# A change to a kernel

A Trainium2 kernel in Tile. Each change is traced through the code before it is run; then its result is given, and at the end why.

## The inputs

The reference program's inputs, by name, type and shape:

~~~text
L0_attn_X: float32 [1, 1024, 256]
L0_attn_ln_w: float32 [256]
L0_attn_ln_b: float32 [256]
L0_attn_W_in: float32 [256, 768]
L0_attn_W_out: float32 [256, 256]
L0_ffn_Wg: float32 [8, 256, 256]
L0_ffn_Wu: float32 [8, 256, 256]
L0_ffn_Wd: float32 [8, 256, 256]
L0_ffn_Ga: float32 [2, 256, 64]
L0_ffn_Gb: float32 [2, 64, 256]
L0_ffn_Ua: float32 [2, 256, 64]
L0_ffn_Ub: float32 [2, 64, 256]
L0_ffn_Da: float32 [2, 256, 64]
L0_ffn_Db: float32 [2, 64, 256]
L0_ffn_Wr: float32 [256, 8]
L0_ffn_temperature: float32 [1]
L1_attn_Wq: float32 [256, 2048]
L1_attn_Wk: float32 [256, 2048]
L1_attn_Wv: float32 [256, 2048]
L1_attn_Wb: float32 [256, 16]
L1_attn_bb: float32 [16]
L1_attn_Wg: float32 [256, 2048]
L1_attn_Wo: float32 [2048, 256]
L1_attn_qconv_w: float32 [2048, 4]
L1_attn_qconv_b: float32 [2048]
L1_attn_kconv_w: float32 [2048, 4]
L1_attn_kconv_b: float32 [2048]
L1_attn_qn_w: float32 [128]
L1_attn_qn_b: float32 [128]
L1_attn_kn_w: float32 [128]
L1_attn_kn_b: float32 [128]
L1_ffn_gate_weight: float32 [16, 256]
L1_ffn_gate_up_weights: float32 [16, 352, 256]
L1_ffn_down_weights: float32 [16, 256, 176]
L1_ffn_shared_gate_up: float32 [704, 256]
L1_ffn_shared_down: float32 [256, 352]
~~~

## The kernel

This version passes the check below. Parts that the changes do not touch are left out, as marked.

~~~python
import math
from contextlib import ExitStack
import concourse.bass as bass
import concourse.tile as tile
from concourse import mybir
from concourse.masks import make_identity
from concourse._compat import with_exitstack
F32 = mybir.dt.float32
AF = mybir.ActivationFunctionType
ALU = mybir.AluOpType
AX = mybir.AxisListType
PSUM = bass.MemoryType.PSUM
P = 128
T = 1024
TT = T // P
HALF = 512
D = 256
KC = D // P
EPS = 1e-5
H = 16
DH = 16
SLOT = 32
ROT = DH // 2
# ... lines 24 to 35 left out
C_LNW, C_LNB, C_QCW, C_KCW, C_QCB, C_KCB, C_QNW, C_QNB, C_KNW, C_KNB, C_ALL = (
    0, 2, 4, 68, 132, 148, 164, 165, 166, 167, 168,
)
class Net:
    def __init__(self, ctx, tc, a, out):
        self.tc, self.nc, self.a, self.out = tc, tc.nc, a, out
        nc = self.nc
        self.const = ctx.enter_context(tc.tile_pool(name="const", bufs=1))
        self.keep = ctx.enter_context(tc.tile_pool(name="keep", bufs=1))
        self.wpool = ctx.enter_context(tc.tile_pool(name="wts", bufs=2))
        self.small = ctx.enter_context(tc.tile_pool(name="small", bufs=4))
        self.row = ctx.enter_context(tc.tile_pool(name="row", bufs=3))
        self.dram = ctx.enter_context(tc.tile_pool(name="dram", bufs=1, space=bass.MemoryType.DRAM))
        self.x = self.keep.tile([P, TT, D], F32, name="x")
        self.acc = self.keep.tile([P, TT, D], F32, name="acc")
        self.hT = self.keep.tile([P, KC, T], F32, name="hT")
        xin = a["x"].rearrange("(t p) d -> p t d", p=P)
        def load_x(i):
            nc.sync.dma_start(out=self.x[:, 2 * i : 2 * i + 2, :], in_=xin[:, 2 * i : 2 * i + 2, :])
        self.load_x = load_x
        self.cp = self.const.tile([P, C_ALL], F32, name="cp")
        load_x(0)
        load_x(1)
        nc.sync.dma_start(out=self.cp, in_=a["cpack"])
        self.ident = self.const.tile([P, P], F32, name="ident")
        make_identity(nc, self.ident)
# ... lines 62 to 77 stand in the diff
                nc.sync.dma_start(out=self.rope, in_=a["rope"].rearrange("(t p) j c -> p t j c", p=P))
                self.low = aw.tile([NL * R0, 6, D], F32, name="low")
                self.attention0()
            self.experts0()
        self.attention1()
        self.experts1()
    def load_first(self, after):
        nc, a = self.nc, self.a
        nc.gpsimd.tensor_copy(self.x[:, 4:8, 0:1], after.unsqueeze(1).to_broadcast([P, 4, 1]))
        nc.gpsimd.tensor_copy(self.w_out[:, 0, 0:1], after)
# ... lines 88 to 90 left out
        for _ in range(2):
            self.load_next(after)
        nc.gpsimd.tensor_copy(self.low[:, :, 0:1], after.unsqueeze(1).to_broadcast([P, 6, 1]))
        names = ("e0_gaT", "e0_gb", "e0_uaT", "e0_ub", "e0_daT", "e0_db")
        for i, name in enumerate(names):
            nc.sync.dma_start(out=self.low[:, i, :], in_=a[name].rearrange("e r f -> (e r) f"))
    def load_next(self, after=None):
# ... lines 98 to 101 left out
        w = self.wpool.tile([P, 3 * FG1 * D], F32, tag="w", name=f"w_{kind}_{g}")
# ... lines 103 to 107 left out
        if kind == "l0f":
            n = 2 * KC * F0
            views = []
            if after is not None:
                nc.gpsimd.tensor_copy(w[:, 0 : 3 * n : n], after.to_broadcast([P, 3]))
            for i, name in enumerate(("e0_wg", "e0_wu", "e0_wd")):
                v = put(i * n, n, 2 * KC, F0)
                src = a[name][2 * g : 2 * g + 2].rearrange("e (k p) f -> p (e k) f", p=P)
                nc.sync.dma_start(out=v, in_=src)
                views.append(v)
        elif kind == "l1a":
# ... lines 119 to 121 left out
            for i, name in enumerate(("wq", "wk", "wv", "wg")):
                v = put(i * n, n, KC, cols)
                src = a[name][:, g * cols : (g + 1) * cols].rearrange("(k p) f -> p k f", p=P)
                nc.sync.dma_start(out=v, in_=src)
                views.append(v)
            v = put(4 * n, HG * D, HG, D)
            src = a["wo"][g * cols : (g + 1) * cols, :].rearrange("(h p) d -> p h d", p=P)
            nc.sync.dma_start(out=v, in_=src)
            views.append(v)
        else:
            lo, cols = L1F[g]
            views = []
            for i, name in enumerate(("e1_gT", "e1_uT")):
                v = put(i * FG1 * D, KC * cols, KC, cols)
                src = a[name][:, lo : lo + cols].rearrange("(k p) f -> p k f", p=P)
                nc.sync.dma_start(out=v, in_=src)
                views.append(v)
            v = put(2 * FG1 * D, FG1 * D, FG1, D)
            full, rest = divmod(cols, P)
            src = a["e1_dT"][lo : lo + full * P, :].rearrange("(f p) d -> p f d", p=P)
            nc.sync.dma_start(out=v[:, 0:full, :], in_=src)
# ... lines 143 to 146 left out
    def scales(self, srcs):
        nc = self.nc
        n = len(srcs)
        mv = self.small.tile([P, n, 2], F32, tag="mv", name="mv")
        for i, src in enumerate(srcs):
            st = self.small.tile([P, 6], F32, tag="st", name="st")
            nc.vector.bn_stats(st, src)
            nc.vector.bn_aggr(mv[:, i, :], st)
        ve, rs, nb = (self.small.tile([P, n], F32, tag=t, name=t) for t in ("ve", "rs", "nb"))
        nc.vector.tensor_scalar(ve, mv[:, :, 1], EPS, None, ALU.add)
        nc.gpsimd.tensor_tensor(rs, ve, self.nhalf[:, 0:n], ALU.pow)
        nc.vector.scalar_tensor_tensor(nb, mv[:, :, 0], -1.0, rs, ALU.mult, ALU.mult)
# ... lines 159 to 204 stand in the diff
        for i in range(2):
            for k in range(KC):
                nc.tensor.transpose(pt[:, k, i, :], h[:, i, k * P : (k + 1) * P], self.ident)
        nc.scalar.copy(
# ... lines 209 to 231 stand in the diff
            if step is not None:
                step(ps)
            n -= 1
    def turn_out(self, ps, tts):
        nc = self.nc
        rs, nb = self.scales([self.acc[:, tt, :] for tt in tts])
        outv = self.out.rearrange("(t p) d -> p t d", p=P)
        for i, tt in enumerate(tts):
            x, acc = self.x[:, tt, :], self.acc[:, tt, :]
            nc.scalar.activation(
                acc, acc, AF.Identity, scale=rs[:, i : i + 1], bias=nb[:, i : i + 1]
            )
            nc.vector.tensor_tensor(x, x, acc, ALU.add)
            nc.sync.dma_start(out=outv[:, tt, :], in_=x)
    def merged(self, ps):
        nc = self.nc
        views = self.loaded[0]
        for e in range(NL):
            r = slice(e * R0, (e + 1) * R0)
            for i in range(3):
                pl = ps.tile([P, KC, D], F32, tag="b1", name="pl")
# ... lines 253 to 258 left out
                nc.vector.tensor_tensor(w, w, pl, ALU.add)
                yield
    def normed0(self, tts):
        nc = self.nc
        n = len(tts)
        mv = self.mv0[:, tts[0] : tts[0] + n, :]
        for i, tt in enumerate(tts):
            st = self.small.tile([P, 6], F32, tag="st", name="st")
            nc.vector.bn_stats(st, self.x[:, tt, :])
            nc.vector.bn_aggr(mv[:, i, :], st)
        ve, rsx = (self.small.tile([P, n], F32, tag=t, name=t) for t in ("ve0", "rsx0"))
        nc.vector.tensor_scalar(ve, mv[:, :, 1], 1.0 + EPS, EPS * EPS, ALU.mult, ALU.add)
        nc.gpsimd.tensor_tensor(rsx, ve, self.nhalf[:, 0:n], ALU.pow)
        xns = []
        for i, tt in enumerate(tts):
            xn = self.row.tile([P, D], F32, tag="h", bufs=6, name="xn")
            nc.vector.tensor_scalar(
                xn, self.x[:, tt, :], mv[:, i, 0:1], rsx[:, i : i + 1], ALU.subtract, ALU.mult
# ... lines 277 to 279 left out
    def normed_by_channel(self, tt, xn, ps):
        nc = self.nc
        pt = ps.tile([P, KC, P], F32, tag="b1", name="pt")
        for k in range(KC):
            nc.tensor.transpose(pt[:, k, :], xn[:, k * P : (k + 1) * P], self.ident)
        for k in range(KC):
            nc.scalar.activation(
                self.hT[:, k, tt * P : (tt + 1) * P], pt[:, k, :], AF.Identity,
                scale=self.cp[:, C_LNW + k : C_LNW + k + 1],
                bias=self.cp[:, C_LNB + k : C_LNB + k + 1],
            )
    def project0(self, tt, ps, qk, va, rotate):
        nc = self.nc
        pq = ps.tile([P, 2 * D], F32, tag="b1", name="pq")
        pv = ps.tile([P, D], F32, tag="b1", name="pv")
        for p, lo, hi in ((pq, 0, 2 * D), (pv, 2 * D, 3 * D)):
# ... lines 296 to 300 left out
        src = pq.rearrange("p (h c) -> p h c", h=2 * H)
        dst = qk[:, tt, :, :, :].rearrange("p j h c -> p (j h) c")
        ra = self.row.tile([P, 2 * H, ROT], F32, tag="ra", bufs=2, name="ra")
        rb = self.row.tile([P, 2 * H, ROT], F32, tag="rb", bufs=2, name="rb")
        cos = self.rope[:, tt, 0, :].unsqueeze(1).to_broadcast([P, 2 * H, ROT])
        sh = [P, 2 * H, ROT // 2]
        sin = self.rope[:, tt, 1, 0 : ROT // 2].unsqueeze(1).to_broadcast(sh)
        nsin = self.rope[:, tt, 2, 0 : ROT // 2].unsqueeze(1).to_broadcast(sh)
        turn = src[:, :, 0:ROT]
        if rotate is not nc.vector:
            turn = self.row.tile([P, 2 * H, ROT], F32, tag="rc", bufs=2, name="rc")
            nc.scalar.copy(turn, src[:, :, 0:ROT])
        rotate.tensor_tensor(ra, turn, cos, ALU.mult)
        rotate.tensor_tensor(rb[:, :, 0:ROT:2], turn[:, :, 1:ROT:2], nsin, ALU.mult)
        rotate.tensor_tensor(rb[:, :, 1:ROT:2], turn[:, :, 0:ROT:2], sin, ALU.mult)
        nc.scalar.copy(dst[:, :, ROT:DH], src[:, :, ROT:DH])
        nc.scalar.copy(va[:, tt, :, 0:DH], pv.rearrange("p (h c) -> p h c", h=H))
        nc.gpsimd.tensor_tensor(dst[:, :, 0:ROT], ra, rb, ALU.add)
    def attention0(self):
        nc, tc = self.nc, self.tc
        G = P // SLOT
# ... lines 322 to 332 stand in the diff
            kT = big.tile([P, NG, T], F32, name="kT")
            for tt in range(TT):
                nc.any.memset(qk[:, tt, :, :, DH:SLOT], 0.0)
                nc.any.memset(qk[:, tt, 1, :, DH : DH + 1], 1.0)
                nc.any.memset(va[:, tt, :, DH:SLOT], 0.0)
                nc.any.memset(va[:, tt, :, DH : DH + 1], 1.0)
            def turned(dst, g, j, hf):
                pt = ps.tile([P, QT, P], F32, tag="b1", name="pt")
                for i in range(QT):
                    s = qk[:, hf * QT + i, j, g * G : (g + 1) * G, :].rearrange("p h c -> p (h c)")
                    nc.tensor.transpose(pt[:, i, :], s, self.ident)
                nc.scalar.copy(dst, pt.rearrange("p a b -> p (a b)"))
# ... lines 345 to 351 left out
            def unsigned(n):
                qh, g = steps[n]
                raws[n] = qkp.tile([P, HALF], F32, tag="qT", bufs=2, name=f"qT_{qh}_{g}")
                turned(raws[n], g, 0, qh)
            def signed(n):
                qh, g = steps[n]
                ready[qh, g] = qkp.tile([P, HALF], F32, tag="qTm", name=f"qTm_{qh}_{g}")
                turned(ready[qh, g], g, 0, qh)
            def largest(first):
                turned(kT[:, 0, half(0)], 0, 1, 0)
                unsigned(0)
                order = [(kh, tt, pair) for kh in range(2) for tt in range(QT) for pair in range(G // 2)]
                for n, (qh, g) in enumerate(steps):
                    raw = raws.pop(n)
                    pm = self.small.tile([P, QT, G, 2], F32, tag="pm", bufs=2, name="pm")
                    for s, (kh, tt, pair) in enumerate(order):
                        if n == 0 and s == len(order) // 2:
                            turned(kT[:, 0, half(1)], 0, 1, 1)
                        scs = [ps.tile([P, HALF], F32, tag="b1", name="sc") for _ in range(2)]
                        for i, sc in enumerate(scs):
                            r = rows(2 * pair + i)
# ... lines 373 to 376 left out
                        for i, sc in enumerate(scs):
                            nc.vector.tensor_reduce(
                                pm[:, tt, 2 * pair + i, kh : kh + 1], sc, AX.X, ALU.max
                            )
                        if s % 2 == 1:
                            next(first, None)
                        then = None
                        if n > 0 and s == 1:
                            then = lambda n=n: signed(n - 1)
                        if n + 1 < len(steps):
                            nqh, ng = steps[n + 1]
                            if nqh == 0 and s in (9, 11) and (n, s) != (0, 9):
                                then = lambda ng=ng, kh=(s - 9) // 2: turned(kT[:, ng, half(kh)], ng, 1, kh)
                            if s == 13 and n > 0:
                                then = lambda n=n: unsigned(n + 1)
                        if s == len(order) - 1:
                            nc.vector.tensor_reduce(
                                qk[:, qh * QT : (qh + 1) * QT, 0, g * G : (g + 1) * G, DH : DH + 1],
                                pm, AX.X, ALU.max, negate=True,
                            )
                            if n == len(steps) - 1:
                                then = lambda n=n: signed(n)
# ... lines 399 to 411 left out
            def attend(qh, g, alone):
                qm = ready.pop((qh, g))
                po = []
                def summed(st, pe):
                    def do(c):
                        if st == 0:
                            po.append(pso.tile([P, HALF], F32, tag="po", name="po"))
                        for j in range(G):
                            nc.tensor.matmul(
                                po[0][rows(j), c], va[:, st, g * G + j, :], pe[j // 2][:, j % 2, c],
                                start=(st == 0), stop=(st == TT - 1 and c.stop == HALF),
                            )
                        if st == TT - 1 and c.stop == HALF:
                            nc.scalar.copy(oT[:, g, half(qh)], po[0])
                    if st == 0:
                        sums.extend([(None, None), (do, slice(0, HALF))])
                    else:
                        sums.extend((do, slice(i * HALF // 2, (i + 1) * HALF // 2)) for i in range(2))
                def score(sc, st, j):
                    nc.tensor.matmul(
                        sc, kT[rows(j), g, st * P : (st + 1) * P], qm[rows(j), :],
                        start=True, stop=True,
                    )
                scale = 1.0 / math.sqrt(DH)
                for st in range(TT):
                    pe = {}
                    pairs = list(reversed(range(G // 2)))
                    if alone():
                        scs = []
                        for pair in pairs:
                            pe[pair] = pp.tile([P, 2, HALF], F32, tag="pe", name="pe")
                            for i in range(2):
                                scs.append((pair, i, ps.tile([P, HALF], F32, tag="b1", name="sc")))
                                score(scs[-1][2], st, 2 * pair + i)
                        for pair, i, sc in scs:
                            nc.scalar.activation(pe[pair][:, i, :], sc, AF.Exp, scale=scale)
                        gather(len(sums))
                        summed(st, pe)
# ... lines 450 to 452 left out
                    for pair in pairs:
                        pe[pair] = pp.tile([P, 2, HALF], F32, tag="pe", name="pe")
                        for i in range(2):
                            sc = ps.tile([P, HALF], F32, tag="b1", name="sc")
                            score(sc, st, 2 * pair + i)
                            nc.scalar.activation(pe[pair][:, i, :], sc, AF.Exp, scale=scale)
# ... lines 459 to 462 left out
                        if pair == pairs[-1]:
                            summed(st, pe)
                        yield False
            def finished_slowly():
                for _ in range(6):
                    yield
                for tp in range(QT // 2):
                    cx = self.row.tile([P, 2, H, DH], F32, tag="h2", name="cx")
                    for i in range(2):
                        tt = 2 * tp + i
                        by_token(tt, cx[:, i, :, :], ps)
                        yield
                        yield
                    cT = by_channel(cx, ps)
                    yield
                    yield
# ... lines 479 to 485 stand in the diff
                pt = ps.tile([P, H, SLOT], F32, tag="b1", name="pt")
                for g in range(NG):
                    nc.tensor.transpose(
                        pt[:, g * G : (g + 1) * G, :].rearrange("p h c -> p (h c)"),
# ... lines 490 to 497 stand in the diff
                for i in range(2):
                    for k in range(KC):
                        nc.tensor.transpose(pc[:, k, i, :], cx[:, i, k * P : (k + 1) * P], self.ident)
                cT = self.row.tile([P, KC, 2, P], F32, tag="cT", bufs=2, name="cT")
                nc.scalar.copy(cT, pc)
                return cT
            def projected(tt, cT, po):
                for k in range(KC):
# ... lines 506 to 514 stand in the diff
                cxs = {}
                def one(tp, i, ps):
                    if i == 0:
                        cxs[tp] = self.row.tile([P, 2, H, DH], F32, tag="h2", name="cx")
                    by_token(2 * tp + i, cxs[tp][:, i, :, :], ps)
                def two(tp, ps):
                    cxs[tp] = by_channel(cxs[tp], ps)
                def three(tp, ps):
                    cT = cxs.pop(tp)
                    po = ps.tile([P, 2, D], F32, tag="b1", name="po")
                    for i in range(2):
                        projected(2 * tp + i, cT[:, :, i, :], po[:, i, :])
                    self.turn_over(ps, [2 * tp, 2 * tp + 1])
                for tp in tps:
                    for i in range(2):
                        yield lambda ps, tp=tp, i=i: one(tp, i, ps)
                for tp in tps:
                    yield lambda ps, tp=tp: two(tp, ps)
                for tp in tps:
                    yield lambda ps, tp=tp: three(tp, ps)
            first, rsx = self.normed0((0, 1))
            second, _ = self.normed0((2, 3))
            self.load_first(rsx[:, 0:1])
            xns = first + second
            for tts in ((4, 5), (6, 7)):
                xns += self.normed0(tts)[0]
            def project(tt):
                if tt + 1 < TT:
# ... lines 543 to 547 left out
            def beside():
                for tt in range(QT + 1, TT):
# ... lines 550 to 552 left out
                next(low)
# ... lines 554 to 557 left out
                ve = self.small.tile([P, TT], F32, tag="ve1", bufs=1, name="ve1")
                nc.vector.tensor_scalar(ve, self.mv0[:, :, 1], EPS, None, ALU.add)
                nc.gpsimd.tensor_tensor(self.rs0, ve, self.nhalf, ALU.pow)
            ahead = largest(beside())
            count = 2 * TT * len(steps)
            pulled = 0
            def pull():
                nonlocal pulled
                pulled += 1
                return next(ahead)
            while pulled < 2 * TT + 4:
# ... lines 569 to 584 stand in the diff
            gather(len(sums))
            for _ in after:
                pass
            self.todo.extend(finished(1))
    def first_k(self, pool, sc, n, k):
        nc = self.nc
        sh = [P, TT, n]
        top = pool.tile([P, TT, 8], F32, name="top8")
        for tt in range(TT):
            nc.vector.max(top[:, tt, :], sc[:, tt, :])
        least = top[:, :, k - 1 : k].to_broadcast(sh)
# ... lines 596 to 599 left out
        more = pool.tile([P, TT, 1], F32, name="more")
        nc.vector.tensor_tensor(gt, sc, least, ALU.is_gt)
        nc.vector.tensor_tensor(eq, sc, least, ALU.is_equal)
        nc.vector.tensor_reduce(more, gt, AX.X, ALU.add)
        nc.vector.tensor_tensor_scan(
            nth.rearrange("p t n -> p (t n)"), within.rearrange("p t n -> p (t n)"),
            eq.rearrange("p t n -> p (t n)"), 0.0, ALU.mult, ALU.add,
        )
        nc.vector.tensor_tensor(nth, nth, more.to_broadcast(sh), ALU.add)
        nc.vector.scalar_tensor_tensor(eq, nth, float(k), eq, ALU.is_le, ALU.mult)
        nc.vector.tensor_tensor(gt, gt, eq, ALU.add)
        return gt
    def by_token(self, pool, ps, w, n):
        nc = self.nc
        wT = pool.tile([n, T], F32, name="wT")
        for hf in range(2):
            pt = ps.tile([n, 4, P], F32, tag="b1", name="pt")
            for i in range(4):
                nc.tensor.transpose(pt[:, i, :], w[:, hf * 4 + i, :], self.ident)
            nc.scalar.copy(wT[:, hf * HALF : (hf + 1) * HALF], pt.rearrange("n a b -> n (a b)"))
        return wT
    def logits(self, ps, wr, n):
        nc = self.nc
        pl = ps.tile([P, TT, n], F32, tag="b1", name="pl")
        for tt in range(TT):
# ... lines 625 to 634 left out
    def gated(self, ps, tmp, wg, wu, mid, m, hf):
# ... lines 636 to 642 left out
        sg = tmp.tile([m, HALF], F32, tag="sg", name="sg")
        nc.scalar.activation(sg, pg, AF.Silu)
        nc.vector.tensor_tensor(mid, sg, pu, ALU.mult)
    def down(self, ps, pieces, first, hf=None, then=None, apart=False):
# ... lines 647 to 651 left out
        for tts in units:
            po = ps.tile([P, len(tts), D], F32, tag="b1", name="po")
            for i, tt in enumerate(tts):
                at = tt - begin
                for n, (left, right) in enumerate(pieces):
                    nc.tensor.matmul(
                        po[:, i, :], left[:, at * P : (at + 1) * P], right,
                        start=(n == 0), stop=(n == len(pieces) - 1),
                    )
            dst = self.acc[:, tts[0] : tts[-1] + 1, :]
            if first:
                nc.scalar.copy(dst, po)
            else:
                nc.vector.tensor_tensor(dst, dst, po, ALU.add)
            if then is not None:
                then(ps, tts)
    def experts(self, ps, tmp, midp, groups, route, weigh, then, join=False):
        nc = self.nc
        def start(g, tiles, hf):
            mid = midp.tile([P, len(tiles), HALF], F32, tag="mid", name=f"mid_{g}_{hf}")
            return g, tiles, hf, mid
        def gates(half, some=slice(None)):
            g, tiles, hf, mid = half
            for i, (wg, wu, right, m, row) in list(enumerate(tiles))[some]:
                self.gated(ps, tmp, wg, wu, mid[0:m, i, :], m, hf)
# ... lines 677 to 679 left out
        def weight(half, i):
            g, tiles, hf, mid = half
            m, row = tiles[i][3:]
            w = weigh(row, m)
            if w is not None:
                v = mid[0:m, i, :]
                nc.vector.tensor_tensor(v, v, w[0:m, hf * HALF : (hf + 1) * HALF], ALU.mult)
        def down(*parts):
            pieces = [
                (mid[0:m, i, :], right)
                for _, tiles, _, mid in parts
                for i, (wg, wu, right, m, row) in enumerate(tiles)
            ]
            g, _, hf, _ = parts[-1]
            last = g == len(groups) - 1
            self.down(ps, pieces, g == 0, hf, then if last else None, join and last and hf == 1)
# ... lines 696 to 699 left out
        for hf in range(2):
            for g, tiles in ((0, a), (1, b)):
                halves[g, hf] = start(g, tiles, hf)
                if (g, hf) == (1, 1):
                    gates(halves[g, hf], slice(0, -2))
                    next(route)
# ... lines 706 to 708 left out
            self.catch_up(ps, len(self.todo))
            if hf == 0:
                next(route)
        for g in range(2):
            for hf in range(2):
                for i in range(len(halves[g, hf][1])):
                    weight(halves[g, hf], i)
        for g in range(2):
            for hf in range(2):
                down(halves[g, hf])
# ... lines 719 to 724 stand in the diff
                    gates(half)
                    if g == len(groups) - 1:
                        down(behind.pop(0), half)
                    else:
                        behind.append(half)
                    continue
                if g == len(groups) - 1 and hf == 1:
                    gates(half, slice(0, 2))
                    down(behind.pop(0))
                    gates(half, slice(2, None))
                    self.catch_up(ps, len(self.todo))
                    down(half)
                    continue
                gates(half)
                behind.append(half)
                while len(behind) > 1:
                    down(behind.pop(0))
# ... lines 742 to 752 stand in the diff
            nc.sync.dma_start(out=temp, in_=a["e0_t"].partition_broadcast(P))
            spreads = {}
            def route():
                w = self.router0(one, ps, wr, temp)
                yield
                spreads["all"] = self.in_dram("w0", self.by_token(one, ps, w, E0), E0)
                yield
            def weigh(row, m):
                if row not in spreads:
                    t = wp.tile([P, T], F32, tag="w", name="w")
                    nc.sync.dma_start(out=t, in_=spreads["all"][row, :].partition_broadcast(P))
                    spreads[row] = t
                return spreads[row]
# ... lines 766 to 776 left out
            self.experts(ps, tmp, midp, groups, route(), weigh, self.turn_over)
    def router0(self, one, ps, wr, temp):
        nc = self.nc
        sh = [P, TT, E0]
        def new(name, shape=sh):
            return one.tile(shape, F32, name=name)
        pl = self.logits(ps, wr, E0)
        rt = new("rt", [P, 1])
        nc.vector.reciprocal(rt, temp)
        z, inh, lo, dist, w, fb = (new(n) for n in ("z", "inh", "lo", "dist", "w", "fb"))
        nc.vector.tensor_scalar(z, pl, rt, -80.0, ALU.mult, ALU.max)
        nc.scalar.activation(z, z, AF.Exp, scale=-1.0)
        nc.vector.tensor_scalar(z, z, 1.0, None, ALU.add)
        nc.vector.reciprocal(inh, z)
        nc.vector.tensor_scalar(lo, inh, float(G_LOWER), None, ALU.is_ge)
        nc.vector.scalar_tensor_tensor(lo, inh, float(G_UPPER), lo, ALU.is_le, ALU.mult)
        nc.vector.tensor_scalar(dist, inh, float(G_CENTER), None, ALU.subtract)
        nc.vector.scalar_tensor_tensor(dist, dist, -1.0, dist, ALU.mult, ALU.max)
        nc.scalar.activation(w, dist, AF.Exp, scale=-1.0 / 0.1)
        nc.vector.tensor_tensor(w, w, lo, ALU.mult)
        nc.scalar.activation(fb, dist, AF.Exp, scale=-1.0 / 0.3)
        def normed(v, s):
            nc.vector.tensor_scalar(s, s, 1e-8, None, ALU.max)
            nc.vector.reciprocal(s, s)
            nc.vector.tensor_tensor(v, v, s.to_broadcast(sh), ALU.mult)
        def total(v, name):
            s = new(name, [P, TT, 1])
            nc.vector.tensor_reduce(s, v, AX.X, ALU.add)
            return s
        top = self.first_k(one, fb, E0, 2)
        nc.vector.tensor_tensor(fb, fb, top, ALU.mult)
        normed(fb, total(fb, "fbs"))
        none = total(w, "ws")
        nc.vector.tensor_scalar(none, none, 1e-8, None, ALU.is_lt)
        some = new("some", [P, TT, 1])
        nc.vector.tensor_scalar(some, none, -1.0, 1.0, ALU.mult, ALU.add)
        nc.vector.tensor_tensor(fb, fb, none.to_broadcast(sh), ALU.mult)
        nc.vector.tensor_tensor(w, w, some.to_broadcast(sh), ALU.mult)
        nc.vector.tensor_tensor(w, w, fb, ALU.add)
        normed(w, total(w, "wt"))
        return w
    def attention1(self):
        nc, tc, a = self.nc, self.tc, self.a
# ... lines 820 to 829 stand in the diff
            nc.sync.dma_start(out=wb, in_=a["wb"].rearrange("(k p) h -> p k h", p=P))
            bb = one.tile([H, 1], F32, name="bb")
# ... lines 832 to 838 stand in the diff
            )
            def flat(v):
                return v.rearrange("h c t -> h (c t)")
            def shares(hf):
                c = slice(hf * HALF, (hf + 1) * HALF)
                pb = ps.tile([H, HALF], F32, tag="b1", name="pb")
                for k in range(KC):
                    nc.tensor.matmul(
                        pb, wb[:, k, :], self.hT[:, k, c], start=(k == 0), stop=(k == KC - 1)
                    )
                nc.scalar.activation(flat(beta)[:, c], pb, AF.Sigmoid, bias=bb)
            def decays():
                pt = ps.tile([P, NC, H], F32, tag="b1", name="pt")
                for i in range(NC):
                    nc.tensor.transpose(pt[:, i, :], beta[:, i, :], self.ident[0:H, 0:H])
                nc.scalar.copy(btok, pt)
                nc.vector.tensor_scalar(decay, beta, -1.0, 1.0, ALU.mult, ALU.add)
# ... lines 856 to 858 left out
                nc.vector.tensor_tensor_scan(flat(prod), flat(decay), flat(begin), 0.0, ALU.mult, ALU.add)
# ... lines 860 to 863 left out
            def convolved(h, hh, w, cw, cb, nw, nb, z):
                px = ps2.tile([P, T], F32, tag="x2", name="px")
                y = two.tile([P, T], F32, tag="y", name="y")
                def taps(lo, hi):
                    nc.scalar.activation(
                        y[:, lo:hi], px[:, lo:hi], AF.Identity,
                        scale=column(cw + 4 * h + 3), bias=column(cb + h),
                    )
                    for j in range(1, 4):
                        at = max(lo, j)
                        nc.vector.scalar_tensor_tensor(
                            y[:, at:hi], px[:, at - j : hi - j], column(cw + 4 * h + 3 - j),
                            y[:, at:hi], ALU.mult, ALU.add,
# ... lines 877 to 893 left out
                st = self.small.tile([P, NC, 6], F32, tag="st8", name="st8")
                for hf in range(2):
                    pt = ps.tile([P, 4, P], F32, tag="b1", name="pt")
                    for i in range(4):
                        n = hf * 4 + i
                        nc.tensor.transpose(pt[:, i, :], y[:, n * P : (n + 1) * P], self.ident)
# ... lines 900 to 902 left out
                def new(name):
                    return self.small.tile([P, NC], F32, tag=name, name=name)
                d, mean, ve, rs, shift = (new(s) for s in ("d8", "mean8", "ve8", "rs8", "shift8"))
# ... lines 906 to 916 left out
                for n in range(NC):
                    nc.scalar.activation(
                        sn[:, n, :], pts[n // 4][:, n % 4, :], AF.Identity,
                        scale=rs[:, n : n + 1], bias=shift[:, n : n + 1],
                    )
                yield
                for hf in range(2):
                    pt = ps.tile([P, 4, P], F32, tag="b1", name="pt")
# ... lines 925 to 1015 left out
            def attend(h):
# ... lines 1017 to 1028 left out
                late = []
# ... lines 1030 to 1032 left out
                for hf in range(2):
# ... lines 1034 to 1043 left out
                    for i, n in enumerate(chunks):
                        nc.tensor.matmul(psc[:, i, :], kn[:, tok(n)], qn[:, tok(n)], start=True, stop=True)
                    pr = two.tile([P, 4, C], F32, tag="pr", name="pr")
                    nc.vector.tensor_tensor(pr, psc, dec[:, hf * 4 : hf * 4 + 4, :], ALU.mult)
                    prs.append(pr)
                    pkv = ps.tile([P, 4, DK], F32, tag="b1", name="pkv")
                    for i, n in enumerate(chunks):
# ... lines 1051 to 1053 left out
                    for i, n in enumerate(chunks):
                        if n == NC - 1:
                            continue
                        new = sp.tile([P, DK], F32, tag="state", name="state")
                        if n == 0:
                            nc.vector.tensor_copy(new, pkv[:, i, :])
                        else:
                            at = n * C + C - 1
                            nc.vector.scalar_tensor_tensor(
                                new, state, prod_h[:, at : at + 1], pkv[:, i, :], ALU.mult, ALU.add
# ... lines 1064 to 1066 left out
                for hf in range(2):
                    chunks = range(hf * 4, hf * 4 + 4)
                    po = ps.tile([P, 4, C], F32, tag="b1", name="po")
                    for i, n in enumerate(chunks):
                        nc.tensor.matmul(
                            po[:, i, :], vb[:, n, hh, :], prs[hf][:, i, :], start=True, stop=(n == 0)
                        )
                        if n > 0:
                            nc.tensor.matmul(
                                po[:, i, :], states[n - 1], qg[:, tok(n)], start=False, stop=True
                            )
                    c = slice(hf * HALF, (hf + 1) * HALF)
                    nc.vector.tensor_tensor(
                        og[:, hh, c], po.rearrange("p a b -> p (a b)"), gate[:, c], ALU.mult
                    )
                    if h == H - 1 and hf == 0:
                        output([hh], 0, lambda ps, tts: late.append(tts))
                        self.turn_over(ps, late[0])
                    elif h == H - 1:
                        self.turn_over(ps, late[1])
# ... lines 1087 to 1090 left out
                if hh == HG - 1:
                    wo = groups.pop(g)[4]
                    pieces = [(og[:, i, :], wo[:, i, :]) for i in range(HG)]
                    if h < H - 1:
                        self.down(ps, pieces, g == 0)
                    self.load_next()
                yield
            for _ in enter(0):
                pass
            for h in range(H):
                ahead = enter(h + 1) if h + 1 < H else iter(())
                for _ in attend(h):
                    next(ahead, None)
                for _ in ahead:
                    pass
# ... lines 1106 to 1116 stand in the diff
            def route():
                w = self.router1(one, ps, wr)
                yield
                spreads["all"] = self.in_dram("w1", self.by_token(one, ps, w, E1), E1)
                yield
            def weigh(lo, m):
                if lo >= FR:
                    return None
                if lo not in spreads:
                    t = wp.tile([P, T], F32, tag="w", name="w")
# ... lines 1127 to 1147 left out
            self.experts(ps, tmp, midp, groups, route(), weigh, self.turn_out, True)
    def router1(self, one, ps, wr):
        nc = self.nc
        sh = [P, TT, E1]
        pl = self.logits(ps, wr, E1)
        top = one.tile([P, TT, 1], F32, name="top")
        nc.vector.tensor_reduce(top, pl, AX.X, ALU.max)
        w = one.tile(sh, F32, name="w")
        nc.vector.tensor_tensor(w, pl, top.to_broadcast(sh), ALU.subtract)
        nc.scalar.activation(w, w, AF.Exp)
        tot = one.tile([P, TT, 1], F32, name="tot")
        nc.vector.tensor_reduce(tot, w, AX.X, ALU.add)
        nc.vector.reciprocal(tot, tot)
        nc.vector.tensor_tensor(w, w, tot.to_broadcast(sh), ALU.mult)
        chosen = self.first_k(one, w, E1, TOP1)
        nc.vector.tensor_tensor(w, w, chosen, ALU.mult)
        return w
@with_exitstack
def sandwich_kernel(ctx: ExitStack, tc: tile.TileContext, a, out):
    Net(ctx, tc, a, out)
# ... lines 1168 to 1227 left out
~~~

## The check

Each version is built for the chip and then run in the instruction-level simulator with its race detector on. The run must end, and the outputs must be finite and agree with the reference within bounds. A version can fail by a data race, a semaphore race, a deadlock, NaN or inf, wrong values, a read of memory that it has not written, or a refusal by the build. The simulator fills memory that was never written with NaN and refuses most reads of bytes that still belong to an earlier tile. Tile gives a tile its slot at its first write; tiles of one tag take their slots in the order in which the code first writes them, while other ready work may be reordered; a deadlock over slots is found when the kernel is built.

## Change 1, to the kernel above

~~~diff
--- before.py
+++ after.py
@@ -62,16 +62,19 @@
         self.nhalf = self.const.tile([P, TT], F32, name="nhalf")
         nc.gpsimd.memset(self.nhalf, -0.5)
         self.mv0 = self.const.tile([P, TT, 2], F32, name="mv0")
+        self.mvs = self.const.tile([P, 3, TT, 2], F32, name="mvs")
+        self.rss = self.const.tile([P, 3, TT], F32, name="rss")
+        self.norms = [0] * (TT // 2)
         self.rs0 = self.const.tile([P, TT], F32, name="rs0")
         self.jobs = [("l0f", g) for g in range(E0 // 2)]
         self.jobs += [("l1a", g) for g in range(H // HG)]
         self.jobs += [("l1f", g) for g in range(len(L1F))]
         self.loaded = []
         self.todo = []
-        with tc.tile_pool(name="late", bufs=1) as late:
+        with tc.tile_pool(name="late", reuse_waits="tile", bufs=1) as late:
             self.w_out = late.tile([P, KC, D], F32, name="w_out")
             self.oT = late.tile([P, H * SLOT // P, T], F32, name="oT")
-            with tc.tile_pool(name="awts", bufs=1) as aw:
+            with tc.tile_pool(name="awts", reuse_waits="tile", bufs=1) as aw:
                 self.w_in = aw.tile([P, KC, 3 * D], F32, name="w_in")
                 self.rope = aw.tile([P, TT, 3, ROT], F32, name="rope")
                 nc.sync.dma_start(out=self.w_in, in_=a["w_in"].rearrange("(k p) f -> p k f", p=P))
@@ -159,46 +162,52 @@
         return rs, nb
     def pair(self, v, tp):
         return [v[:, 2 * tp + i, :] for i in range(2)]
-    def turn_over_slowly(self, ps, tp, acc):
-        nc = self.nc
+    def pinned(self, ins):
+        return self.tc.keep_in_program_order(ins)
+    def turning(self, ps, tp, acc=None):
+        nc, pinned = self.nc, self.pinned
         xs, accs = self.pair(self.x, tp), self.pair(self.acc, tp)
         def small(tag, *shape):
             return self.small.tile([P, 2, *shape], F32, tag=tag, name=tag)
         def stats(mv, i, src):
             st = self.small.tile([P, 6], F32, tag="st", name="st")
-            nc.vector.bn_stats(st, src)
-            nc.vector.bn_aggr(mv[:, i, :], st)
-        def scale(mv):
-            ve, rs, nb = small("ve"), small("rs"), small("nb")
-            nc.vector.tensor_scalar(ve, mv[:, :, 1], EPS, None, ALU.add)
+            pinned(nc.vector.bn_stats(st, src))
+            pinned(nc.vector.bn_aggr(mv[:, i, :], st))
+        def scale(mv, rs):
+            ve = small("ve")
+            pinned(nc.vector.tensor_scalar(ve, mv[:, :, 1], EPS, None, ALU.add))
             nc.gpsimd.tensor_tensor(rs, ve, self.nhalf[:, 0:2], ALU.pow)
-            nc.vector.scalar_tensor_tensor(nb, mv[:, :, 0], -1.0, rs, ALU.mult, ALU.mult)
-            return rs, nb
-        mv = small("mv", 2)
+        n = self.norms[tp]
+        self.norms[tp] += 1
+        mv, rs = (v[:, n, 2 * tp : 2 * tp + 2] for v in (self.mvs, self.rss))
         for i in range(2):
-            acc(i)
+            if acc is not None:
+                acc(i)
             yield
             stats(mv, i, accs[i])
             yield
-        rs, nb = scale(mv)
+        scale(mv, rs)
         yield
-        mv = small("mv", 2)
+        mv2, rs2 = small("mv", 2), small("rs")
         for i, x in enumerate(xs):
-            nc.vector.scalar_tensor_tensor(x, accs[i], rs[:, i : i + 1], x, ALU.mult, ALU.add)
+            pinned(nc.vector.scalar_tensor_tensor(x, accs[i], rs[:, i : i + 1], x, ALU.mult, ALU.add))
             yield
-            stats(mv, i, x)
+            stats(mv2, i, x)
             yield
-        rs2, nb2 = scale(mv)
+        scale(mv2, rs2)
+        yield
+        nb = small("nb")
+        pinned(nc.vector.scalar_tensor_tensor(nb, mv2[:, :, 0], -1.0, rs2, ALU.mult, ALU.mult))
+        yield
         h = self.row.tile([P, 2, D], F32, tag="h2", name="h")
         for i, x in enumerate(xs):
             nc.scalar.activation(
-                h[:, i, :], x, AF.Identity, scale=rs2[:, i : i + 1], bias=nb2[:, i : i + 1]
+                h[:, i, :], x, AF.Identity, scale=rs2[:, i : i + 1], bias=nb[:, i : i + 1]
             )
-            yield
-        for i, x in enumerate(xs):
-            nc.gpsimd.tensor_scalar(x, x, nb[:, i : i + 1], None, ALU.add)
+        ps = (yield) or ps
         self.turn(ps, h, tp)
         yield
+    PIECES = 12
     def turn(self, ps, h, tp):
         nc = self.nc
         pt = ps.tile([P, KC, 2, P], F32, tag="b1", name="pt")
@@ -209,23 +218,21 @@
             self.hT[:, :, 2 * tp * P : (2 * tp + 2) * P], pt.rearrange("p k i t -> p k (i t)")
         )
     def turn_over(self, ps, tts):
-        nc = self.nc
-        tp = tts[0] // 2
-        xs = self.pair(self.x, tp)
-        rs, nb = self.scales(self.pair(self.acc, tp))
-        for i, x in enumerate(xs):
-            nc.vector.scalar_tensor_tensor(
-                x, self.acc[:, 2 * tp + i, :], rs[:, i : i + 1], x, ALU.mult, ALU.add
-            )
-        rs2, nb2 = self.scales(xs)
-        h = self.row.tile([P, 2, D], F32, tag="h2", name="h")
-        for i, x in enumerate(xs):
-            nc.scalar.activation(
-                h[:, i, :], x, AF.Identity, scale=rs2[:, i : i + 1], bias=nb2[:, i : i + 1]
-            )
-        for i, x in enumerate(xs):
-            nc.gpsimd.tensor_scalar(x, x, nb[:, i : i + 1], None, ALU.add)
-        self.todo.extend([None, None, lambda ps: self.turn(ps, h, tp)])
+        t = self.turning(ps, tts[0] // 2)
+        for _ in range(self.PIECES):
+            next(t)
+        self.todo.extend([None, None, lambda ps: t.send(ps)])
+    def shifted(self):
+        nc = self.nc
+        lost = self.small.tile([P, 3, TT], F32, tag="lost", bufs=1, name="lost")
+        shift = self.small.tile([P, TT], F32, tag="shift", bufs=1, name="shift")
+        nc.gpsimd.tensor_tensor(lost, self.mvs[:, :, :, 0], self.rss, ALU.mult)
+        nc.gpsimd.tensor_tensor(shift, lost[:, 0, :], lost[:, 1, :], ALU.add)
+        nc.gpsimd.tensor_tensor(shift, shift, lost[:, 2, :], ALU.add)
+        nc.gpsimd.tensor_scalar(shift, shift, -1.0, None, ALU.mult)
+        for tt in range(TT):
+            x = self.x[:, tt, :]
+            self.pinned(nc.scalar.activation(x, x, AF.Identity, bias=shift[:, tt : tt + 1]))
     def catch_up(self, ps, n):
         while self.todo and n > 0:
             step = self.todo.pop(0)
@@ -322,11 +329,11 @@
         NG = H // G
         QT = TT // 2
         with ExitStack() as ctx:
-            big = ctx.enter_context(tc.tile_pool(name="a_big", bufs=1))
-            qkp = ctx.enter_context(tc.tile_pool(name="a_qk", bufs=2))
-            pp = ctx.enter_context(tc.tile_pool(name="a_p", bufs=6))
-            ps = ctx.enter_context(tc.tile_pool(name="a_ps", bufs=7, space=PSUM))
-            pso = ctx.enter_context(tc.tile_pool(name="a_pso", bufs=1, space=PSUM))
+            big = ctx.enter_context(tc.tile_pool(name="a_big", reuse_waits="tile", bufs=1))
+            qkp = ctx.enter_context(tc.tile_pool(name="a_qk", reuse_waits="tile", bufs=2))
+            pp = ctx.enter_context(tc.tile_pool(name="a_p", reuse_waits="tile", bufs=6))
+            ps = ctx.enter_context(tc.tile_pool(name="a_ps", reuse_waits="tile", bufs=7, space=PSUM))
+            pso = ctx.enter_context(tc.tile_pool(name="a_pso", reuse_waits="tile", bufs=1, space=PSUM))
             qk = big.tile([P, TT, 2, H, SLOT], F32, name="qk")
             va = big.tile([P, TT, H, SLOT], F32, name="va")
             oT = self.oT
@@ -479,7 +486,7 @@
                     def acc(i):
                         po = ps.tile([P, D], F32, tag="b1", name="po")
                         projected(2 * tp + i, cT[:, :, i, :], po)
-                    for _ in self.turn_over_slowly(ps, tp, acc):
+                    for _ in self.turning(ps, tp, acc):
                         yield
                         yield
             def by_token(tt, dst, ps):
@@ -490,8 +497,10 @@
                         oT[:, g, tt * P : (tt + 1) * P], self.ident,
                     )
                 rec = self.small.tile([P, H, 1], F32, tag="rec", name="rec")
-                nc.vector.reciprocal(rec, pt[:, :, DH : DH + 1])
-                nc.vector.tensor_tensor(dst, pt[:, :, 0:DH], rec.to_broadcast([P, H, DH]), ALU.mult)
+                self.pinned(nc.vector.reciprocal(rec, pt[:, :, DH : DH + 1]))
+                self.pinned(
+                    nc.vector.tensor_tensor(dst, pt[:, :, 0:DH], rec.to_broadcast([P, H, DH]), ALU.mult)
+                )
             def by_channel(cx, ps):
                 cx = cx.rearrange("p i h c -> p i (h c)")
                 pc = ps.tile([P, KC, 2, P], F32, tag="b1", name="pc")
@@ -506,9 +515,11 @@
                     nc.tensor.matmul(
                         po, cT[:, k, :], self.w_out[:, k, :], start=(k == 0), stop=(k == KC - 1)
                     )
-                nc.vector.scalar_tensor_tensor(
-                    self.acc[:, tt, :], self.x[:, tt, :], self.rs0[:, tt : tt + 1], po,
-                    ALU.mult, ALU.add,
+                self.pinned(
+                    nc.vector.scalar_tensor_tensor(
+                        self.acc[:, tt, :], self.x[:, tt, :], self.rs0[:, tt : tt + 1], po,
+                        ALU.mult, ALU.add,
+                    )
                 )
             def finished(qh):
                 tps = range(qh * QT // 2, (qh + 1) * QT // 2)
@@ -569,16 +580,17 @@
                 then = pull()
                 if then:
                     then()
-            after = iter(())
+            after, then, late = iter(()), None, 2
             for n, (qh, g) in enumerate(steps):
                 if n == NG:
                     after = finished_slowly()
-                then = None
                 for inside in attend(qh, g, lambda: pulled == count):
                     if inside:
                         then = pull()
                         continue
-                    if then:
+                    if pulled == count and late > 0:
+                        late -= 1
+                    elif then:
                         then()
                         then = None
                     next(after, None)
@@ -719,6 +731,8 @@
         behind = []
         for g in range(2, len(groups)):
             tiles = groups[g]()
+            if join and g == 3:
+                self.shifted()
             for hf in range(2):
                 half = start(g, tiles, hf)
                 if join and g >= len(groups) - 2 and (g, hf) != (len(groups) - 2, 0):
@@ -742,11 +756,11 @@
     def experts0(self):
         nc, tc, a = self.nc, self.tc, self.a
         with ExitStack() as ctx:
-            one = ctx.enter_context(tc.tile_pool(name="b_one", bufs=1))
-            midp = ctx.enter_context(tc.tile_pool(name="b_mid", bufs=4))
-            tmp = ctx.enter_context(tc.tile_pool(name="b_tmp", bufs=3))
-            wp = ctx.enter_context(tc.tile_pool(name="b_w", bufs=4))
-            ps = ctx.enter_context(tc.tile_pool(name="b_ps", bufs=8, space=PSUM))
+            one = ctx.enter_context(tc.tile_pool(name="b_one", reuse_waits="tile", bufs=1))
+            midp = ctx.enter_context(tc.tile_pool(name="b_mid", reuse_waits="tile", bufs=4))
+            tmp = ctx.enter_context(tc.tile_pool(name="b_tmp", reuse_waits="tile", bufs=3))
+            wp = ctx.enter_context(tc.tile_pool(name="b_w", reuse_waits="tile", bufs=4))
+            ps = ctx.enter_context(tc.tile_pool(name="b_ps", reuse_waits="tile", bufs=8, space=PSUM))
             wr = one.tile([P, KC, E0], F32, name="wr")
             nc.sync.dma_start(out=wr, in_=a["e0_wr"].rearrange("(k p) e -> p k e", p=P))
             temp = one.tile([P, 1], F32, name="temp")
@@ -820,10 +834,10 @@
         C = P
         NC = T // C
         with ExitStack() as ctx:
-            one = ctx.enter_context(tc.tile_pool(name="c_one", bufs=1))
-            sp = ctx.enter_context(tc.tile_pool(name="c_st", bufs=9))
-            ps = ctx.enter_context(tc.tile_pool(name="c_ps", bufs=4, space=PSUM))
-            ps2 = ctx.enter_context(tc.tile_pool(name="c_ps2", bufs=2, space=PSUM))
+            one = ctx.enter_context(tc.tile_pool(name="c_one", reuse_waits="tile", bufs=1))
+            sp = ctx.enter_context(tc.tile_pool(name="c_st", reuse_waits="tile", bufs=9))
+            ps = ctx.enter_context(tc.tile_pool(name="c_ps", reuse_waits="tile", bufs=4, space=PSUM))
+            ps2 = ctx.enter_context(tc.tile_pool(name="c_ps2", reuse_waits="tile", bufs=2, space=PSUM))
             idr = one.tile([P, NC, C], F32, name="idr")
             nc.vector.tensor_copy(idr, self.ident.unsqueeze(1).to_broadcast([P, NC, C]))
             wb = one.tile([P, KC, H], F32, name="wb")
@@ -832,7 +846,7 @@
             nc.sync.dma_start(out=bb, in_=a["bb"].unsqueeze(1))
             btok = one.tile([P, NC, H], F32, name="btok")
             rows = self.dram.tile([2, H, T], F32, name="rows")
-            two = ctx.enter_context(tc.tile_pool(name="c_two", bufs=2))
+            two = ctx.enter_context(tc.tile_pool(name="c_two", reuse_waits="tile", bufs=2))
             beta, decay, begin, prod = (
                 two.tile([H, NC, C], F32, tag=t, name=s)
                 for t, s in (("y", "beta"), ("qg", "decay"), ("sn", "begin"), ("gate", "prod"))
@@ -1106,11 +1120,11 @@
     def experts1(self):
         nc, tc, a = self.nc, self.tc, self.a
         with ExitStack() as ctx:
-            one = ctx.enter_context(tc.tile_pool(name="d_one", bufs=1))
-            midp = ctx.enter_context(tc.tile_pool(name="d_mid", bufs=4))
-            tmp = ctx.enter_context(tc.tile_pool(name="d_tmp", bufs=3))
-            wp = ctx.enter_context(tc.tile_pool(name="d_w", bufs=7))
-            ps = ctx.enter_context(tc.tile_pool(name="d_ps", bufs=8, space=PSUM))
+            one = ctx.enter_context(tc.tile_pool(name="d_one", reuse_waits="tile", bufs=1))
+            midp = ctx.enter_context(tc.tile_pool(name="d_mid", reuse_waits="tile", bufs=4))
+            tmp = ctx.enter_context(tc.tile_pool(name="d_tmp", reuse_waits="tile", bufs=3))
+            wp = ctx.enter_context(tc.tile_pool(name="d_w", reuse_waits="tile", bufs=7))
+            ps = ctx.enter_context(tc.tile_pool(name="d_ps", reuse_waits="tile", bufs=8, space=PSUM))
             wr = one.tile([P, KC, E1], F32, name="wr")
             nc.sync.dma_start(out=wr, in_=a["e1_wrT"].rearrange("(k p) e -> p k e", p=P))
             spreads = {}
~~~

### Trace

1. Hunks in order.
   - Constants: `mvs` [P,3,TT,2], `rss` [P,3,TT] and the Python list `norms` are added. Pools `late` and `awts` get `reuse_waits="tile"`.
   - `turn_over_slowly` becomes `turning`. Statistics of acc go into `mvs` and `rss`, the second pair uses tags mv, rs and nb, DVE instructions are wrapped in `pinned`, and the two gpsimd adds of nb to x are gone.
   - `turn_over` drives `turning` for 12 pieces and queues a `send`. `shifted` is new, with tags lost and shift.
   - The attention0 pools get `reuse_waits`; `by_token` and `projected` are pinned.
   - The attend loop gets a carried `then` and `late = 2`.
   - `experts` calls `shifted` at `join and g == 3`.
   - The pools of experts0, attention1 and experts1 get `reuse_waits`.

2. Does `PIECES = 12` stop at the right yield? The acc loop yields twice per i, so 4. `scale(mv, rs)` then yield makes 5. The x loop yields twice per i, so 9. `scale(mv2, rs2)` gives 10 and nb gives 11. The two h activations are followed by `ps = (yield) or ps`, the 12th. Twelve `next` calls halt exactly there. `t.send(ps)` supplies the pool, runs `self.turn`, and meets the last `yield`, so no StopIteration escapes. A fresh `t` is bound per call, so the lambda does not share generators. With the plain `for` of `finished_slowly`, the yield returns None and `or ps` keeps the old pool. The slow path had 4+1+4+1+2+1 = 13 yields and now has 4+1+4+1+1+1+1 = 13.

3. Are the new slices legal and in range? For tp=0, n=0: `mvs[:, 0, 0:2]` is [P,2,2], and `mv[:, i, :]` is [P,2] for bn_aggr. `rss[:, 0, 0:2]` is [P,2], the shape of `ve`. For tp=3, n=2: tokens 6:8 of 8. The gpsimd pow writes SBUF, and its result is read as a [P,1] fp32 scalar by scalar_tensor_tensor. No gpsimd operand is in PSUM.

4. Can n reach 3? Each tp is turned in attention0 (`finished_slowly` for tp 0 and 1, since QT // 2 = 2, and `finished(1)` for 2 and 3), once in experts0 through `then if last`, and once in attention1 through `late[0]`, `late[1]` and whatever lines 1087 to 1090 do for the second half. That is three, indices 0, 1, 2. The remaining attention1 calls are in left-out lines that the diff does not touch; every token tile needed its hT before experts1 already.

5. Is dropping the nb add correct between turns? Old x was x + rs·acc − rs·mean. New x lacks a constant per token. The readers of x between turns are the second statistics and h. For h, mean2 grows by that constant and variance is unchanged, so `x*rs2 - mean2*rs2` is the same value. In `projected`, `self.x[:, tt, :]` is read before that tile's first turn: the slow path calls acc(0) and acc(1) before the x loop, and `three` calls both `projected` before `turn_over`. The next x update adds rs·acc on top of the unshifted x, so the missing constants simply add up: Σ mean_n·rs_n over n = 0, 1, 2.

6. Does `shifted` restore that sum? `lost = mvs[:, :, :, 0] * rss` is [P,3,TT] on both sides. `lost[:,0]+lost[:,1]`, then `+lost[:,2]`, then times −1 gives shift [P,TT]. Eight ACT Identity instructions compute x + shift[:, tt]. The sign matches the removed nb. All of `mvs` and `rss` is written by then, because turn_over's first 12 pieces run at the call, in attention1 or earlier. The bytes are not only queued in todo, which holds merely the transpose piece. GpSimd to GpSimd through lost and shift stays within the same partitions, hence the same Q7 core, and Tile adds the waits besides.

7. Is it before `turn_out`? The `then` fires only for `last = g == len(groups) - 1`. If there are four groups, g=3 is last, and `self.shifted()` stands before the hf loop and its downs. With more groups it is earlier still. With three groups it would never run. L1F is left out. However, the old condition `g >= len(groups) - 2 and (g, hf) != (len(groups) - 2, 0)` inside a loop starting at 2 is written for len(groups) − 2 ≥ 2. experts0 has join False, so it does not shift early. turn_out's `x + acc` reads shifted x, ordered by the tile dependency ACT to DVE.

8. Small-tag slots. Per turn: st four times, ve twice, mv, rs and nb once each, under bufs=4. Each is read within a few instructions. mv2 and rs2 are requested before the x loop but slotted at first write. If pinning keeps DVE in the order of the code, where every reader precedes the writer that reuses its slot, it draws no backward edge. `lost` and `shift` are bufs=1 and written by one call. Their growth plus `mvs` and `rss` is 192+96+96+32 = 416 bytes before padding; the total cannot be formed.

9. Attend loop: could the delayed `then` lose `signed(7)`? G=4 and NG=4, so steps has 8 entries and count = 128. 20 pulls are done before, leaving 108. Where the True yields stand is left out. At one pull per pair, an attend pulls 16, so the last pull is the 12th of attend index 6, the second pair of st=5. Its False yield takes late 2→1. At st=6 `alone()` holds; one yield takes late to 0. At st=7 the third False yield runs `then()`, before `attend(1, 3)` executes `ready.pop`. With two False yields per alone st it comes earlier still. Resetting `then` outside the step loop cannot repeat a call, since it is cleared after running.

10. Does the delay strain slots? signed(7) takes one b1 bank of seven and a qTm slot of two. The slot is that of step 5's tile, whose readers precede; step 6's scores are mostly issued by then. No cycle appears.

11. Other neighbours. The h activations now follow nb rather than having nb2 beside them; the gpsimd x adds disappear with their waits, and later writers of x are ordered by Tile. The `reuse_waits="tile"` option and `keep_in_program_order` are in no printed definition, and the Trainium skill does not say what `keep_in_program_order` does. Read by name, they alter the waits for reused memory and the scheduling order. A hole there would show as a race or deadlock, but no printed line shows one.

12. Precision: the unshifted mean of x adds at most the sum of three mean·rs values, small against fp32 with bn_stats centring.

13. Forecast: a pass. The riskiest new access is `shifted` reading all of `mvs` and `rss` and rewriting x before turn_out. It is closed by `if join and g == 3: self.shifted()` preceding the last group's downs, with `self.norms[tp] += 1` filling all three rows. The residual risk is the group count and the builder options.

Verdict before the run: it passes the check (chance of passing: 80 in 100).

### Result

The version passed the check.

## Why change 1 passed

A near version deadlocked:

~~~text
DeadlockException: Deadlock detected!
Tile w_l1f_2_8163 (needed by I-8164, InstDMACopy from kernel.py::139) is waiting for a slot of tag 'w' of pool 'wts' (bufs=2); all of that tag's slots are held by w_l1f_0_7361, w_l1f_1_7851.
Tile mv_7815 (needed by I-7819, InstBNStatsAggregate from kernel.py::174) is waiting for a slot of tag 'mv' (without tag= or offset=, a tile's tag is its name) of pool 'small' (bufs=4); all of that tag's slots are held by mv_7691, mv_7730, mv_7771, mv_7804.
If the tiles on a line above must be live at the same time, raise bufs= for their tag or give some of them another tag.
  line 1234, in kernel: with tile.TileContext(nc) as tc:
~~~

From that version to this one (the hunks that bear on the fault; one other is left out):

~~~diff
--- before.py
+++ after.py
@@ -63,6 +63,7 @@
         nc.gpsimd.memset(self.nhalf, -0.5)
         self.mv0 = self.const.tile([P, TT, 2], F32, name="mv0")
-        self.shift = self.const.tile([P, TT], F32, name="shift")
-        nc.gpsimd.memset(self.shift, 0.0)
+        self.mvs = self.const.tile([P, 3, TT, 2], F32, name="mvs")
+        self.rss = self.const.tile([P, 3, TT], F32, name="rss")
+        self.norms = [0] * (TT // 2)
         self.rs0 = self.const.tile([P, TT], F32, name="rs0")
         self.jobs = [("l0f", g) for g in range(E0 // 2)]
@@ -173,10 +174,11 @@
             pinned(nc.vector.bn_stats(st, src))
             pinned(nc.vector.bn_aggr(mv[:, i, :], st))
-        def scale(mv):
-            ve, rs = small("ve"), small("rs")
+        def scale(mv, rs):
+            ve = small("ve")
             pinned(nc.vector.tensor_scalar(ve, mv[:, :, 1], EPS, None, ALU.add))
             nc.gpsimd.tensor_tensor(rs, ve, self.nhalf[:, 0:2], ALU.pow)
-            return rs
-        mv = small("mv", 2)
+        n = self.norms[tp]
+        self.norms[tp] += 1
+        mv, rs = (v[:, n, 2 * tp : 2 * tp + 2] for v in (self.mvs, self.rss))
         for i in range(2):
             if acc is not None:
@@ -185,7 +187,7 @@
             stats(mv, i, accs[i])
             yield
-        rs = scale(mv)
+        scale(mv, rs)
         yield
-        mv2 = small("mv", 2)
+        mv2, rs2 = small("mv", 2), small("rs")
         for i, x in enumerate(xs):
             pinned(nc.vector.scalar_tensor_tensor(x, accs[i], rs[:, i : i + 1], x, ALU.mult, ALU.add))
@@ -204,7 +206,4 @@
             )
         ps = (yield) or ps
-        lost, shift = small("lost"), self.shift[:, 2 * tp : 2 * tp + 2]
-        pinned(nc.gpsimd.tensor_tensor(lost, mv[:, :, 0], rs, ALU.mult))
-        pinned(nc.gpsimd.tensor_tensor(shift, shift, lost, ALU.subtract))
         self.turn(ps, h, tp)
         yield
@@ -225,9 +224,14 @@
         self.todo.extend([None, None, lambda ps: t.send(ps)])
     def shifted(self):
+        nc = self.nc
+        lost = self.small.tile([P, 3, TT], F32, tag="lost", bufs=1, name="lost")
+        shift = self.small.tile([P, TT], F32, tag="shift", bufs=1, name="shift")
+        nc.gpsimd.tensor_tensor(lost, self.mvs[:, :, :, 0], self.rss, ALU.mult)
+        nc.gpsimd.tensor_tensor(shift, lost[:, 0, :], lost[:, 1, :], ALU.add)
+        nc.gpsimd.tensor_tensor(shift, shift, lost[:, 2, :], ALU.add)
+        nc.gpsimd.tensor_scalar(shift, shift, -1.0, None, ALU.mult)
         for tt in range(TT):
             x = self.x[:, tt, :]
-            self.pinned(
-                self.nc.scalar.activation(x, x, AF.Identity, bias=self.shift[:, tt : tt + 1])
-            )
+            self.pinned(nc.scalar.activation(x, x, AF.Identity, bias=shift[:, tt : tt + 1]))
     def catch_up(self, ps, n):
         while self.todo and n > 0:
~~~

The risk is the split of `turning`: `turn_over` runs 12 pieces and queues the rest in `self.todo`. Anything read after `ps = (yield) or ps` holds its slot until that read, which only a later `catch_up` traces, has run.

In the near version the first `mv = small("mv", 2)` was still read there, by `pinned(nc.gpsimd.tensor_tensor(lost, mv[:, :, 0], rs, ALU.mult))`. Each turn took two `mv` tiles and kept one past the queueing. The message shows the end: `mv_7815` waits while `mv_7691`, `mv_7730`, `mv_7771` and `mv_7804` hold all four slots. `w_l1f_2_8163` also waits, behind `w_l1f_0_7361` and `w_l1f_1_7851`. Likely the pinned Pool reads could not be scheduled before the statistics that needed the slot. The message does not name that edge.

This version puts the first statistics and scale into `self.mvs` and `self.rss`, const tiles with a place per norm and token pair. No slot is reused, no pinned Pool work follows the twelfth stop, and `shifted` forms `lost` once. The slotted `mv2` is last read by `nb`, before the twelfth stop; of the rotating tiles written before that stop, the queued piece reads only `h`.

The deciding rule comes from the message: a tile needs a free slot of its tag.

On a chip. No chip run of this version is shown, and a pass in the simulator leaves that open.

The trace in hindsight. Steps 2 and 6 decided it: 12 pieces leave "merely the transpose piece" queued, and `mvs` and `rss` are filled at the call. Step 2 miscounts the old slow path: no yield followed `rs2, nb2 = scale(mv)`, so it had 4+1+4+2+1 = 12 yields, not 13, and the new path has one more. That does not touch the twelve pieces. Step 8 counts one slotted `mv` per turn, correctly, but never says that moving the first one out of `small` removes the hold across the queue. Its "draws no backward edge" rests on a guess about pinning.

Step 11 is false in "rather than having nb2 beside them": the old `rs2, nb2 = scale(mv)` also came before `h`.

Steps 4, 7 and 9 lean on left-out lines (the second `turn_over`, the length of `L1F`, the True yields). The pass settles, for the simulator, the group count, the builder options and the delayed `then`.

To carry over. When a generator's tail is queued for later, list each rotating tile that pinned instructions in that tail still read and count its tag's slots over all queued tails.
